# Giving the FF2 product one output bank per row tile, and re-timing the layer-norm and FFN work on the Pool, Activation, Vector and Tensor queues

A Trainium2 kernel in raw Bass, reviewed for correctness before it was run.

## The reference

~~~python
import numpy as np
import jax
import jax.numpy as jnp
def _softmax(x, axis=-1):
    return jax.nn.softmax(x, axis=axis)
def _gelu(x):
    return jax.nn.gelu(x, approximate=True)
def _silu(x):
    return jax.nn.silu(x)
def _sigmoid(x):
    return jax.nn.sigmoid(x)
def _layernorm(x, axis=-1, eps=1e-05):
    m = jnp.mean(x, axis=axis, keepdims=True)
    v = jnp.var(x, axis=axis, keepdims=True)
    return (x - m) / jnp.sqrt(v + eps)
def _scatter_add(tgt, idx, src, axis=0):
    return tgt.at[idx].add(src)
def _segment_sum(src, seg, n):
    return jax.ops.segment_sum(src, seg, n)
kernel_name = 'mk_xattn_ffn_d1_seqx_r4_bb728b'
def setup_inputs(seed: int=0):
    np.random.seed(seed)
    _w = jnp.asarray
    def _rec_inputs():
        import jax
        import jax.numpy as jnp
        _rk = jax.random.key(seed)
        x = 7.22e-05 + 1 * jax.random.normal(jax.random.fold_in(_rk, 1), (8, 512, 256), jnp.float32)
        _lenS = 512 - jax.random.randint(jax.random.fold_in(_rk, 7), (8,), 0, max(1, 512 // 4) + 1, jnp.int32)
        _lenS2 = 64 - jax.random.randint(jax.random.fold_in(_rk, 8), (8,), 0, max(1, 64 // 4) + 1, jnp.int32)
        _ctx_1024P = jax.random.normal(jax.random.fold_in(_rk, 11), (8, 16, 256), jnp.float32)
        _ctx_1024c = jax.random.dirichlet(jax.random.fold_in(_rk, 511), 0.3 * jnp.ones((16,), jnp.float32), (8, 64))
        _ctx_1024t = jnp.einsum('bsk,bkd->bsd', _ctx_1024c, _ctx_1024P)
        _ctx_1024t = _ctx_1024t * jax.lax.rsqrt(jnp.mean(jnp.square(_ctx_1024t)) + 1e-12) * 0.953939
        ctx_1024 = 4.13588e-05 + 0.999923 * (_ctx_1024t + 0.3 * jax.random.normal(jax.random.fold_in(_rk, 611), (8, 64, 256), jnp.float32))
        return (x, ctx_1024)
    x, ctx_1024 = _rec_inputs()
    def _L0_xattn_setup():
        import jax, jax.numpy as jnp
        import numpy as np
        B, S, D, DFF = (4, 512, 256, 1024)
        EPS = 1e-05
        def layernorm(x, gamma, beta):
            mu = jnp.mean(x, axis=-1, keepdims=True)
            var = jnp.var(x, axis=-1, keepdims=True)
            return (x - mu) * jax.lax.rsqrt(var + EPS) * gamma + beta
        def attention(Q, K, V, causal):
            d_k = Q.shape[-1]
            scores = jnp.einsum('bqd,bkd->bqk', Q, K) / jnp.sqrt(jnp.asarray(d_k, Q.dtype))
            if causal:
                q_len, k_len = (scores.shape[-2], scores.shape[-1])
                mask = jnp.tril(jnp.ones((q_len, k_len), dtype=bool))
                scores = jnp.where(mask[None], scores, jnp.asarray(-jnp.inf, scores.dtype))
            w = jax.nn.softmax(scores, axis=-1)
            return jnp.einsum('bqk,bkd->bqd', w, V)
        key = jax.random.key(seed)
        ks = jax.random.split(key, 12)
        sd = 0.02
        return {'y': jax.random.normal(ks[0], (B, S, D), jnp.float32), 'Z': jax.random.normal(ks[1], (B, S, D), jnp.float32), 'w1': jax.random.normal(ks[2], (D, DFF), jnp.float32) * sd, 'b1': jnp.zeros((DFF,), jnp.float32), 'w2': jax.random.normal(ks[3], (DFF, D), jnp.float32) * sd, 'b2': jnp.zeros((D,), jnp.float32), 'g1': jnp.ones((D,), jnp.float32), 'beta1': jnp.zeros((D,), jnp.float32), 'g2': jnp.ones((D,), jnp.float32), 'beta2': jnp.zeros((D,), jnp.float32), 'g3': jnp.ones((D,), jnp.float32), 'beta3': jnp.zeros((D,), jnp.float32)}
    _L0_xattn_all = _L0_xattn_setup()
    _L0_xattn_in = {k: v for k, v in _L0_xattn_all.items() if k in ('w1', 'b1', 'w2', 'b2', 'g1', 'beta1', 'g2', 'beta2', 'g3', 'beta3')}
    del _L0_xattn_all
    def _L0_ffn_setup():
        import jax, jax.numpy as jnp
        import numpy as np
        BLOCK = 16
        _GRID = jnp.array([0.0, 0.5, 1.0, 1.5, 2.0, 3.0, 4.0, 6.0], dtype=jnp.float32)
        _MID = jnp.array([0.25, 0.75, 1.25, 1.75, 2.5, 3.5, 5.0], dtype=jnp.float32)
        def fp4_quant_dequant(x):
            shape = x.shape
            xb = x.reshape(shape[:-1] + (shape[-1] // BLOCK, BLOCK))
            scale = jnp.max(jnp.abs(xb), axis=-1, keepdims=True) / 6.0
            scale = jnp.maximum(scale, jnp.float32(1e-12))
            xn = xb / scale
            idx = jnp.searchsorted(_MID, jnp.abs(xn))
            q = _GRID[idx] * jnp.sign(xn) * scale
            return q.reshape(shape)
        def fp4_linear(x, w):
            xq = fp4_quant_dequant(x)
            wq = fp4_quant_dequant(w)
            return jnp.einsum('bsk,nk->bsn', xq, wq)
        key = jax.random.key(seed)
        k1, k2, k3, k4 = jax.random.split(key, 4)
        H, I = (256, 704)
        x = jax.random.normal(k1, (4, 1024, H), dtype=jnp.float32)
        w_gate = jax.random.normal(k2, (I, H), dtype=jnp.float32) * 0.02
        w_up = jax.random.normal(k3, (I, H), dtype=jnp.float32) * 0.02
        w_down = jax.random.normal(k4, (H, I), dtype=jnp.float32) * 0.02
        return {'x': x, 'w_gate': w_gate, 'w_up': w_up, 'w_down': w_down}
    _L0_ffn_all = _L0_ffn_setup()
    _L0_ffn_in = {k: v for k, v in _L0_ffn_all.items() if k in ('w_gate', 'w_up', 'w_down')}
    del _L0_ffn_all
    return {'x': x, 'ctx_1024': ctx_1024, 'L0_xattn_w1': _L0_xattn_in['w1'], 'L0_xattn_b1': _L0_xattn_in['b1'], 'L0_xattn_w2': _L0_xattn_in['w2'], 'L0_xattn_b2': _L0_xattn_in['b2'], 'L0_xattn_g1': _L0_xattn_in['g1'], 'L0_xattn_beta1': _L0_xattn_in['beta1'], 'L0_xattn_g2': _L0_xattn_in['g2'], 'L0_xattn_beta2': _L0_xattn_in['beta2'], 'L0_xattn_g3': _L0_xattn_in['g3'], 'L0_xattn_beta3': _L0_xattn_in['beta3'], 'L0_ffn_w_gate': _L0_ffn_in['w_gate'], 'L0_ffn_w_up': _L0_ffn_in['w_up'], 'L0_ffn_w_down': _L0_ffn_in['w_down']}
def reference(x, ctx_1024, L0_xattn_w1, L0_xattn_b1, L0_xattn_w2, L0_xattn_b2, L0_xattn_g1, L0_xattn_beta1, L0_xattn_g2, L0_xattn_beta2, L0_xattn_g3, L0_xattn_beta3, L0_ffn_w_gate, L0_ffn_w_up, L0_ffn_w_down):
    import jax
    import jax.numpy as jnp
    def _L0_xattn_ref(y, Z, w1, b1, w2, b2, g1, beta1, g2, beta2, g3, beta3):
        import jax, jax.numpy as jnp
        import numpy as np
        B, S, D, DFF = (4, 512, 256, 1024)
        EPS = 1e-05
        def layernorm(x, gamma, beta):
            mu = jnp.mean(x, axis=-1, keepdims=True)
            var = jnp.var(x, axis=-1, keepdims=True)
            return (x - mu) * jax.lax.rsqrt(var + EPS) * gamma + beta
        def attention(Q, K, V, causal):
            d_k = Q.shape[-1]
            scores = jnp.einsum('bqd,bkd->bqk', Q, K) / jnp.sqrt(jnp.asarray(d_k, Q.dtype))
            if causal:
                q_len, k_len = (scores.shape[-2], scores.shape[-1])
                mask = jnp.tril(jnp.ones((q_len, k_len), dtype=bool))
                scores = jnp.where(mask[None], scores, jnp.asarray(-jnp.inf, scores.dtype))
            w = jax.nn.softmax(scores, axis=-1)
            return jnp.einsum('bqk,bkd->bqd', w, V)
        sa = attention(y, y, y, causal=True)
        y = layernorm(y + sa, g1, beta1)
        ca = attention(y, Z, Z, causal=False)
        y = layernorm(y + ca, g2, beta2)
        h = jax.nn.relu(jnp.einsum('bsd,df->bsf', y, w1) + b1)
        ff = jnp.einsum('bsf,fd->bsd', h, w2) + b2
        y = layernorm(y + ff, g3, beta3)
        return y
    def _L0_ffn_ref(x, w_gate, w_up, w_down):
        import jax, jax.numpy as jnp
        import numpy as np
        BLOCK = 16
        _GRID = jnp.array([0.0, 0.5, 1.0, 1.5, 2.0, 3.0, 4.0, 6.0], dtype=jnp.float32)
        _MID = jnp.array([0.25, 0.75, 1.25, 1.75, 2.5, 3.5, 5.0], dtype=jnp.float32)
        def fp4_quant_dequant(x):
            shape = x.shape
            xb = x.reshape(shape[:-1] + (shape[-1] // BLOCK, BLOCK))
            scale = jnp.max(jnp.abs(xb), axis=-1, keepdims=True) / 6.0
            scale = jnp.maximum(scale, jnp.float32(1e-12))
            xn = xb / scale
            idx = jnp.searchsorted(_MID, jnp.abs(xn))
            q = _GRID[idx] * jnp.sign(xn) * scale
            return q.reshape(shape)
        def fp4_linear(x, w):
            xq = fp4_quant_dequant(x)
            wq = fp4_quant_dequant(w)
            return jnp.einsum('bsk,nk->bsn', xq, wq)
        gate = fp4_linear(x, w_gate)
        y = fp4_linear(x, w_up)
        h = jax.nn.silu(gate) * y
        return fp4_linear(h, w_down)
    x = x + _L0_xattn_ref(_layernorm(x, axis=-1), ctx_1024, L0_xattn_w1, L0_xattn_b1, L0_xattn_w2, L0_xattn_b2, L0_xattn_g1, L0_xattn_beta1, L0_xattn_g2, L0_xattn_beta2, L0_xattn_g3, L0_xattn_beta3)
    x = x + _L0_ffn_ref(_layernorm(x, axis=-1), L0_ffn_w_gate, L0_ffn_w_up, L0_ffn_w_down)
    return x
_drawn_inputs = setup_inputs
def setup_inputs(seed=0):
    import zlib
    import numpy as np
    out = dict(_drawn_inputs(seed))
    spreads = {'L0_xattn_b1': (0.0, 0.359),
     'L0_xattn_b2': (0.0, 0.1),
     'L0_xattn_g1': (1.0, 0.2),
     'L0_xattn_beta1': (0.0, 0.1),
     'L0_xattn_g2': (1.0, 0.2),
     'L0_xattn_beta2': (0.0, 0.1),
     'L0_xattn_g3': (1.0, 0.2),
     'L0_xattn_beta3': (0.0, 0.1)}
    factors = {'L0_ffn_w_gate': 3.829, 'L0_ffn_w_up': 3.658, 'L0_ffn_w_down': 3.625}
    for name, (base, spread) in spreads.items():
        noise = np.random.default_rng([zlib.crc32(name.encode()), seed]).standard_normal(out[name].shape)
        drawn = base * np.exp(spread * noise) if base else spread * noise
        out[name] = jnp.asarray(drawn.astype(out[name].dtype))
    for name, factor in factors.items():
        out[name] = (out[name] * factor).astype(out[name].dtype)
    return out
~~~

## The kernel before

This version passed the check below.

Parts that the change does not touch are left out, as marked.

~~~python
import concourse.bass as bass
from concourse import mybir
from contextlib import ExitStack
F32 = mybir.dt.float32
F32R = mybir.dt.float32r
ALU = mybir.AluOpType
ACT = mybir.ActivationFunctionType
AX = mybir.AxisListType
def layer_program(nc, x, ctx_in, w1, b1, w2, b2, g1, beta1, g2, beta2, g3, beta3,
                  w_gate, w_up, w_down, out):
    P = 128
    B, S, D = x.shape
    SC = ctx_in.shape[1]
    DFF = w1.shape[1]
    FI = w_gate.shape[0]
    T = 2
    ROWS = T * P
    KC = D // P
    FC = DFF // P
    HALVES = S // ROWS
    PAIRS = B * HALVES
    BLK = 16
    FB = FI // BLK
    XB = D // BLK
    GH = FI // 2
    IC = -(-FI // P)
    IW = IC * P
    TAIL = FI - (IC - 1) * P
    UN = IC
    EPS = 1e-5
    SCALE = float(D) ** -0.5
    TOP = D * SCALE
    LIFT = 2.0 ** 22
    LIFT_MIN = 2.0 ** 22 + 1.0
    SIXTH = 1.0 / 6.0
    SIXTH_UP = SIXTH * (1.0 + 3.5 * 2.0 ** -24)
    SIXTH_DOWN = SIXTH - 2.0 ** -25
    SCALE_MIN = 1e-12
    es = ExitStack()
    with es:
        def sb(name, shape, dt=F32):
            return es.enter_context(nc.sbuf_tensor(name, shape, dt))
        def sem(name):
            return es.enter_context(nc.semaphore(name))
# ... lines 45 to 135 left out
        R = es.enter_context(nc.psum_tensor("R", [P, 4 * 512], F32))
        h_abs = R[:, 0:FI]
        TR = [es.enter_context(nc.psum_tensor(f"TR{i}", [P, 512], F32)) for i in range(2)]
        O = [es.enter_context(nc.psum_tensor(f"O{i}", [P, 512], F32)) for i in range(2)]
# ... lines 140 to 179 left out
        cpv_done = sem("cpv_done")
        z2_set, y2_set = sem("z2_set"), sem("y2_set")
        n2_turned, y2T_hi_set, y2T_lo_set = sem("n2_turned"), sem("y2T_hi_set"), sem("y2T_lo_set")
        ff1_done, relu_set, h_hi_set, h_lo_set, h_lo_last = (sem(n) for n in (
            "ff1_done", "relu_set", "h_hi_set", "h_lo_set", "h_lo_last"))
        ff2_done, z3_set = sem("ff2_done"), sem("z3_set")
        xb_set, y3_set, x1_set = sem("xb_set"), sem("y3_set"), sem("x1_set")
        xq_amax, xq_div, xq_rec = sem("xq_amax"), sem("xq_div"), sem("xq_rec")
        xq_scaled, xq_abs, xq_lifted, xq_grid, xq_set = sem("xq_scaled"), sem("xq_abs"), sem("xq_lifted"), sem("xq_grid"), sem("xq_set")
        xq_turned, xqT_hi_set, xqT_lo_set = sem("xq_turned"), sem("xqT_hi_set"), sem("xqT_lo_set")
        gate_done, up_done, silu_set, h_set = sem("gate_done"), sem("up_done"), sem("silu_set"), sem("h_set")
        hq_amax, hq_div, hq_rec = sem("hq_amax"), sem("hq_div"), sem("hq_rec")
        hq_scaled, hq_abs, hq_lifted, hq_grid, hq_set = sem("hq_scaled"), sem("hq_abs"), sem("hq_lifted"), sem("hq_grid"), sem("hq_set")
        hq_turned, hqT_hi_set, hqT_lo_set = sem("hq_turned"), sem("hqT_hi_set"), sem("hqT_lo_set")
        down_done, x2_set = sem("down_done"), sem("x2_set")
        first_hi, first_lo = sem("first_hi"), sem("first_lo")
        part_amax, part_div, part_rec = sem("part_amax"), sem("part_div"), sem("part_rec")
        part_scaled, part_abs, part_lifted = sem("part_scaled"), sem("part_abs"), sem("part_lifted")
        part_grid, part_set, part_turned = sem("part_grid"), sem("part_set"), sem("part_turned")
        part_hi, part_lo = sem("part_hi"), sem("part_lo")
        x2_out = [sem(f"x2_out{i}") for i in range(2)]
        x_v = x.rearrange("b (h t p) d -> b h p t d", h=HALVES, t=T)
        out_v = out.rearrange("b (h t p) d -> b h p t d", h=HALVES, t=T)
        A, F, Q = 1, 2, 3
        FF2_CUT = 5 * FC // 8
        FF2_TURN = FC // 2
        FIRST = 3
        HEAD = 3
        FIRST_RUN = IC // 2 + 1
        DIAG, FULL = 2, 3
        TURNED = 2 * 512
        def wait(eng, s, b, h, lag, k, j):
            mul, add = HALVES * k, k * (h - lag) + j
            if isinstance(b, int):
                if mul * b + add > 0:
                    eng.wait_ge(s, min(mul * b + add, k * PAIRS))
            else:
                assert FIRST * mul + add > 0
                eng.wait_ge(s, b * mul + add)
        def wait_alone(eng, s, b, h, lag, k, j):
            wait(eng, s, b, h, lag, k, j)
            eng.sem_inc(waits_passed, 1)
        def wait_batch(eng, s, b, k, j):
            if isinstance(b, int):
                if k * b + j > 0:
                    eng.wait_ge(s, min(k * b + j, k * B))
            else:
                assert FIRST * k + j > 0
                eng.wait_ge(s, b * k + j)
        def live(b, h, lag):
            return not isinstance(b, int) or 0 <= HALVES * b + h - lag < PAIRS
        def slots(eng, slot, start, end):
            for n in range(start, HALVES * FIRST):
                slot(n // HALVES, n % HALVES)
            with eng.Fori(FIRST, B - 1) as b:
                for h in range(HALVES):
                    slot(b, h)
            for n in range(PAIRS - HALVES, end):
                slot(n // HALVES, n % HALVES)
        def blocks(ap):
            return ap.rearrange("p (n k) -> p n k", k=BLK)
        def per_block(ap, n):
            return ap.unsqueeze(2).to_broadcast([P, n, BLK])
        HALF = IC // 2 * P
        PARTS = (slice(0, HALF), slice(HALF, FI))
        PART_BLOCKS = (slice(0, HALF // BLK), slice(HALF // BLK, FB))
        TURNED_PARTS = (slice(0, HALF), slice(HALF, IW))
        def part_width(s):
            return PARTS[s].stop - PARTS[s].start
        def part_abs_bank(s):
            return TR[s][:, 0:part_width(s)]
        def part_turned_bank(s):
            return bank(2 + s)[:, 0:HALF]
        NG = 2 * UN // 3 + KC
        def w_group(g):
            if g < 4:
                return w_raw[:, 3 * g:3 * g + 3, :].rearrange("p u d -> p (u d)"), 3 * D
            return wd_raw[:, g - 4, :], FI
        W_BASE = (0, 1024, 0, 1024, 1024, 0)
        def w_dest(g, hi):
            src = R[:, W_BASE[g]:W_BASE[g] + IW]
            if g < 4:
                m, u = g // 2, 3 * (g % 2)
                dst = (gu_hi if hi else gu_lo)[:, :, m, P * u:P * (u + 3)]
                return dst, src.rearrange("p (c r) -> p c r", c=KC)
            dst = (wd_hi if hi else wd_lo)[:, :, P * (g - 4):P * (g - 3)]
            return dst, src.rearrange("p (c r) -> p c r", c=IC)
        def w_upper(act, g):
            dst, src = w_dest(g, True)
# ... lines 269 to 272 left out
        def _(sp):
# ... lines 274 to 281 left out
            def load_ffn(w, m, w_in):
                UF = (UN - 1) * P
# ... lines 284 to 300 left out
            for raw, f0, f1 in w2_raw:
                sp.dma_start(raw, w2[P * f0:P * f1, :].rearrange("(c p) d -> p c d", p=P)).then_inc(w2_in, 16)
            sp.dma_start(wd_raw[:], w_down.rearrange("(c p) f -> p c f", p=P)).then_inc(wd_in, 16)
            load_row(g3, g3_row, rows3_in)
            load_row(beta3, beta3_row, rows3_in)
            sp.dma_start(x_res[0][:], x_v[0, 0]).then_inc(xres_in[0], 16)
            def slot(b, h):
# ... lines 308 to 322 left out
                if live(b, h, Q + 1):
                    for t in range(T):
                        wait_alone(sp, x2_set, b, h, Q + 1, T, t + 1)
                        sp.dma_start(out_v[b - 2, h, :, t, :], x2[:, t, :]).then_inc(x2_out[t], 16)
            slots(sp, slot, 0, PAIRS + Q + 2)
# ... lines 328 to 330 left out
        def _(pool):
# ... lines 332 to 360 left out
            def shift2_row_set():
                pool.wait_ge(rows2_in, 16 * 3)
                pool.tensor_tensor(shift2_row[:], beta2_row[:], b2_row[:], ALU.add).then_inc(shift2_set, 1)
                pool.wait_ge(shift2_set, 1)
            def after_shift(i, b, h, lag):
                wait(pool, ln_shift[i], b, h, lag, 1, 1)
            def power(i, b, h, lag, ts):
                k = T // len(ts)
                t0 = ts[0]
# ... lines 370 to 385 left out
            def context_values(b):
                wait_batch(pool, ctx_rows_in, b, 32, 32)
                wait_batch(pool, ctx_lo_set, b, 1, 0)
                pool.tensor_tensor(ctx_vals[:], ctx_rows[:], beta1_row[:], ALU.add).then_inc(ctx_vals_set, 1)
            def masks(b, h):
                wait_alone(pool, exp_diag, b, h, 0, 1, 1)
                v = e_diag[:, P:3 * P].rearrange("p (i q) -> p i q", i=2)
                pool.affine_select(out=v, in_=v, compare_op=ALU.is_ge, fill=0.0, base=0,
                                   pattern=[[0, 2], [1, P]], channel_multiplier=-1).then_inc(masked, 1)
            def h_lower_last(b, h):
                wait(pool, h_hi_set, b, h, F, 4, 4)
                pool.tensor_tensor(hT_lo[:, 6:8, :], hT[:, 6:8, :], hT_hi[:, 6:8, :].bitcast(F32),
                                   ALU.subtract).then_inc(h_lo_last, 1)
            def residual(b, h):
                pool.wait_ge(xres_in[h], b * 16)
                wait(pool, x1_set, b, h, F + 1, T, T)
                for t in range(T):
                    pool.tensor_tensor(xb[:, t, :], x_res[h][:, t, :], beta3_row[:],
                                       ALU.add).then_inc(xb_set, 1)
            def y_rows(b, h, norm1, t):
                if norm1:
                    gain_rows(b, h, A, t, 1, z1, y1[:, t, :], g1_row, y1_set)
                else:
                    gain_rows(b, h, F, t, 2, z2, y2[t][:], g2_row, y2_set)
            def slot(b, h):
                a, f, q = live(b, h, A), live(b, h, F), live(b, h, Q)
                f1, q1 = live(b, h, Q), live(b, h, Q + 1)
                front = live(b, h, 0)
                g = h - 1
                if f1:
                    gamma3(b, g, 0)
                    x1_sum(b, g, 0)
                    power(3, b, g, F, (1,))
                if q1:
                    unscale_h(b, g, 1)
                if f1:
                    power(4, b, g, F, (0,))
                    if isinstance(b, int) and HALVES * b + h == Q:
                        w_unscaled(5)
                    gamma3(b, g, 1)
                    x1_sum(b, g, 1)
                if a:
                    power(1, b, h, A, (0, 1))
                if f1:
                    scale_x(b, g, 0)
                    power(4, b, g, F, (1,))
                    unscale_x(b, g, 0)
                    scale_x(b, g, 1)
                if front:
                    masks(b, h)
                if f1:
                    unscale_x(b, g, 1)
                if a:
                    y_rows(b, h, True, 0)
                    y_rows(b, h, True, 1)
                if f:
                    y_rows(b, h, False, 0)
                    y_rows(b, h, False, 1)
                    residual(b, h)
                if front and h == 0:
                    context_values(b)
                if q:
                    scale_h(b, h, 0)
                if f:
                    h_lower_last(b, h)
                if live(b, h + 1, 0):
                    power(0, b, h + 1, 0, (0, 1))
                if a:
                    power(2, b, h, A, (0, 1))
                if q:
                    unscale_h(b, h, 0)
                if f and not a:
                    return
                if q:
                    scale_h(b, h, 1)
                if f:
                    power(3, b, h, F, (0,))
            def gamma3(b, h, t):
                wait(pool, ln_out[3], b, h, F, T, t + 1)
                pool.tensor_tensor(z3[:, t, :], z3[:, t, :], g3_row[:], ALU.mult).then_inc(y3_set, 1)
            def x1_sum(b, h, t):
                wait(pool, y3_set, b, h, F, T, t + 1)
                wait(pool, xb_set, b, h, F, T, t + 1)
                wait(pool, x2_set, b, h, Q + 1, T, t + 1)
                pool.tensor_tensor(x1[(h - F) % 2][:, t, :], z3[:, t, :], xb[:, t, :], ALU.add).then_inc(x1_set, 1)
            def scale_x(b, h, t):
                wait(pool, xq_rec, b, h, F, T, t + 1)
# ... lines 473 to 489 left out
            def tail(b, h):
                g = h - 1
                power(3, b, g, F, (0,))
                power(4, b, g, F, (0,))
                pool.wait_ge(ln_shift[4], 1)
                scale_h(b, g, 1)
                scale_x(b, g, 0)
                power(3, b, g, F, (1,))
                unscale_x(b, g, 0)
                power(4, b, g, F, (1,))
                pool.wait_ge(ln_shift[4], 2)
                scale_x(b, g, 1)
# ... lines 502 to 558 left out
        def _(act):
# ... lines 560 to 576 left out
            def w2_upper(i):
                raw, f0, f1 = w2_raw[i]
                act.wait_ge(w2_in, 16 * 2)
                act.activation(w2_hi[:, f0:f1, :], raw, ACT.Copy).then_inc(w2_hi_set, 1)
            def shift2_upper():
                act.wait_ge(shift2_set, 1)
# ... lines 583 to 617 left out
            def relu_upper(b, h, js):
                for j in js:
                    wait(act, relu_set, b, h, F, FC, 2 * j + 2)
                    act.activation(hT_hi[:, 2 * j:2 * j + 2, :], hT[:, 2 * j:2 * j + 2, :],
                                   ACT.Copy).then_inc(h_hi_set, 1)
            def hT_upper(b, h, t):
                wait(act, hq_turned, b, h, Q, T, t + 1)
                act.activation(hqT_hi[:, t, :], R[:, TURNED:TURNED + IW], ACT.Copy).then_inc(hqT_hi_set, 1)
# ... lines 626 to 668 left out
            def cp_upper(b, h):
                wait(act, cp_turned, b, h, A, 1, 1)
                act.activation(cpT[:], TR[1][:, 0:ROWS], ACT.Copy).then_inc(cp_hi_set, 1)
            def slot(b, h):
                a, f, q = live(b, h, A), live(b, h, F), live(b, h, Q)
                f1, q1 = live(b, h, Q), live(b, h, Q + 1)
                front = live(b, h, 0)
                early = isinstance(b, int) and HALVES * b + h == Q
                g = h - 1
                if f1:
                    norm(3, b, g, F, 0, T, z3[:, 0, :], z3[:, 0, :])
                if f:
                    y2T_upper(b, h)
                if front:
                    norm_x(b, h)
                if f1:
                    norm(3, b, g, F, 1, T, z3[:, 1, :], z3[:, 1, :])
                if q1:
                    hT_upper(b, g, 1)
                if early:
                    w_upper(act, 4)
                if front:
                    copy_y0T(b, h)
                if a:
                    norm(1, b, h, A, 0, 1, z1[:, 0, :], z1[:, 0, :])
                    norm(1, b, h, A, 1, 1, z1[:, 1, :], z1[:, 1, :])
                if early:
                    relu(b, h, (0, 1))
                if f1:
                    abs_x(b, g, 0)
                if f and not early:
                    relu(b, h, (0, 1))
                if front:
                    exp_scores(b, h)
# ... lines 703 to 705 left out
                if f:
                    relu_upper(b, h, (0,))
                if f1:
                    abs_x(b, g, 1)
                if f:
# ... lines 711 to 734 left out
                if q:
                    silu(b, h, 1, (0, 1))
                    abs_h(b, h, 0)
                if f and not a:
                    return
                if q:
# ... lines 741 to 863 left out
        def _(pe):
# ... lines 865 to 930 left out
            def gate_up(b, h, t, s):
                if s == 0:
                    wait(pe, xqT_hi_set, b, h, Q, T, t + 1)
                    wait(pe, xqT_lo_set, b, h, Q, T, t + 1)
                if t == 0 and s == 0:
                    wait(pe, relu_set, b, h, F, FC, FC // 2)
                elif t == 0:
                    wait(pe, relu_set, b, h, F, FC, FC)
                else:
                    wait(pe, h_set, b, h, Q, 2 * T, s + 1)
                for m, done in ((0, gate_done), (1, up_done)):
# ... lines 942 to 967 left out
                q0 = ROWS * h
                if h == 1:
                    for key in keys:
                        for c in range(KC):
                            last = mm(bank(FULL)[:, ROWS * key:ROWS * (key + 1)], y0T[:, c, P * key:P * (key + 1)],
                                      y0T[:, c, q0:q0 + ROWS], start=(c == 0), stop=(c == KC - 1))
                    if keys[-1] == T - 1:
                        last.then_inc(scores_full, 1)
            def values(b, h, t):
                half = 1 - h
                if t == 0:
                    wait(pe, masked, b, h, A, 1, 1)
                    if half == 1:
                        wait_batch(pe, exp_full, b, 1, 0)
                    wait(pe, z2_set, b, h, F, T, T)
                else:
                    wait(pe, z3_set, b, h, F + 1, T, T)
                lhs = []
                if half == 1:
                    lhs += [(key, e_full[:, ROWS * key + P * t:ROWS * key + P * (t + 1)]) for key in range(T)]
                lhs.append((T * half, e_diag[:, 2 * P + P * t:3 * P + P * t]))
                if t == 1:
                    lhs.append((T * half + 1, e_diag[:, P:2 * P]))
                for i, (key, e) in enumerate(lhs):
                    last = mm(O[t][:, 0:D + 1], e, y0[:, key, :], start=(i == 0), stop=(i == len(lhs) - 1))
                last.then_inc(pv_done, 1)
            def ff1(b, h, fs):
                if fs[0] == 0:
                    wait(pe, y2T_hi_set, b, h, F, 1, 1)
                    wait(pe, y2T_lo_set, b, h, F, 1, 1)
                    wait(pe, hq_grid, b, h, Q + 1, T, T)
                elif fs[0] == FC // 2:
                    wait(pe, hqT_lo_set, b, h, Q + 1, T, T)
                    wait(pe, exp_diag, b, h, 0, 1, 1)
                    if h == 1:
                        wait_batch(pe, exp_full, b, 1, 1)
                for f in fs:
                    o = bank(f // 2)[:, ROWS * (f % 2):ROWS * (f % 2 + 1)]
                    cols = slice(P * f, P * (f + 1))
# ... lines 1007 to 1012 left out
            def turn_hq(b, h, t):
                wait(pe, hq_set, b, h, Q, T, t + 1)
                if t == 0:
                    wait(pe, h_set, b, h, Q, 2 * T, 2 * T)
                else:
                    wait(pe, hqT_lo_set, b, h, Q, T, 1)
                for i in range(IC):
# ... lines 1020 to 1028 left out
                o = O[t][:, 0:D]
                for i in range(i0, i1):
                    hi, lo = hqT_hi[:, t, P * i:P * (i + 1)], hqT_lo[:, t, P * i:P * (i + 1)]
                    mm(o, hi, wd_hi[:, i, :], start=(i == 0), stop=False)
                    mm(o, hi, wd_lo[:, i, :], start=False, stop=False)
                    last = mm(o, lo, wd_hi[:, i, :], start=False, stop=(i == IC - 1))
                if i1 == IC:
                    last.then_inc(down_done, 1)
            def ff2(b, h, t, fs):
                if t == 0:
                    n = fs[-1] // 2 + 1
                    wait(pe, h_hi_set, b, h, F, 4, n)
                    wait(pe, h_lo_set, b, h, F, 3, min(n, 3))
                    if n == 4:
                        wait(pe, h_lo_last, b, h, F, 1, 1)
                    if fs[0] == 0:
                        wait(pe, x2_set, b, h, Q + 1, T, T)
                else:
                    wait(pe, z3_set, b, h, F, T, 1)
                o = O[1][:, 0:D]
                if fs[0] == 0:
                    mm(o, ones[:], shift_parts[:], start=True, stop=False)
                for f in fs:
                    hi, lo = hT_hi[:, f, P * t:P * (t + 1)], hT_lo[:, f, P * t:P * (t + 1)]
                    mm(o, hi, w2_hi[:, f, :], start=False, stop=False)
                    mm(o, hi, w2_lo[:, f, :], start=False, stop=False)
                    last = mm(o, lo, w2_hi[:, f, :], start=False, stop=(f == FC - 1))
                if f == FC - 1:
                    last.then_inc(ff2_done, 1)
            def cross_values(b, h):
                wait(pe, cp_hi_set, b, h, A, 1, 1)
                wait(pe, cp_lo_set, b, h, A, 1, 1)
                if h == 1:
                    wait_batch(pe, ctx_hi_set, b, 1, 1)
                    wait_batch(pe, ctx_lo_set, b, 1, 1)
                wait(pe, x2_set, b, h, Q + 1, T, 1)
                for t in range(T):
                    o = O[0][:, D * t:D * (t + 1)]
# ... lines 1067 to 1101 left out
            def slot(b, h):
# ... lines 1103 to 1108 left out
                if a:
                    values(b, h, 1)
                if q1:
                    down(b, h - 1, 0)
                if f:
                    ready_for_ff1(b, h)
                    ff1(b, h, (0,))
                if isinstance(b, int) and HALVES * b + h == Q:
                    w_turn(4, FC, HEAD, 0)
                if q1:
                    turn_hq(b, h - 1, 1)
                if front:
# ... lines 1121 to 1127 left out
                if a:
                    turn_z1(b, h)
                if isinstance(b, int) and HALVES * b + h == Q:
                    w_turn(5, FC + FC // 2, 0, 0)
                if q1:
                    down(b, h - 1, 1)
                if f:
# ... lines 1135 to 1141 left out
                if q:
                    ready_for_gate_up(b, h)
                    gate_up(b, h, 0, 0)
                    turn_xq(b, h, 1)
                if a:
                    turn_cross(b, h)
                if q:
                    gate_up(b, h, 0, 1)
                    gate_up(b, h, 1, 0)
                if a:
                    cross_values(b, h)
                if q:
                    gate_up(b, h, 1, 1)
                if f:
                    ready_for_ff2(b, h)
                    ff2(b, h, 0, range(FC))
                    ff2(b, h, 1, range(FF2_TURN))
                if q:
                    turn_hq(b, h, 0)
                if front and h == 0:
                    turn_context(b)
                if f:
                    ff2(b, h, 1, range(FF2_TURN, FC))
            def last_gate_up(b, h, t, s):
                if s == 0:
                    wait(pe, xqT_hi_set, b, h, Q, T, t + 1)
                    wait(pe, xqT_lo_set, b, h, Q, T, t + 1)
                if t > 0:
                    wait(pe, h_set, b, h, Q, 2 * T, s + 1)
                for m, done in ((0, gate_done), (1, up_done)):
                    o = bank(2 * s + m)[:, 0:part_width(s)]
# ... lines 1173 to 1178 left out
            def split_turn(b, h):
                wait(pe, hq_set, b, h, Q, T, T)
                wait(pe, z3_set, b, h, F, T, T)
                for i in range(IC):
                    o, k = (TR[1], i) if i < IC // 2 else (O[1], i - IC // 2)
                    last = turn(o[:, P * k:P * (k + 1)], hq[:, 1, P * i:P * (i + 1)])
                last.then_inc(hq_turned, 1)
# ... lines 1186 to 1198 left out
            def part_down(b, h, s):
                pe.wait_ge(part_hi, s + 1)
                pe.wait_ge(part_lo, s + 1)
                wait(pe, x2_set, b, h, Q + 1, T, T)
                o = O[1][:, 0:D]
                for i in range(IC // 2 * s, IC // 2 * (s + 1)):
# ... lines 1205 to 1210 left out
            def tail(b, h):
# ... lines 1212 to 1228 left out
                part_turn(b, h, 0)
                wait(pe, x2_set, b, h, Q + 1, T, 1)
                down(b, h, 0)
                part_turn(b, h, 1)
# ... lines 1233 to 1285 left out
        def _(dve):
# ... lines 1287 to 1313 left out
            def w_lift(g):
                width, r = w_group(g)[1], g % 2
                dve.wait_ge(wq_abs, g + 1)
                v.scalar_tensor_tensor(hs[:, r, 0:width], ha[:, r, 0:width], LIFT_MIN, hs[:, r, 0:width],
                                       ALU.max, ALU.add).then_inc(wq_lifted, 1)
            def w_drop(g):
                width, r = w_group(g)[1], g % 2
# ... lines 1321 to 1346 left out
            def b1_folded():
                dve.wait_ge(b1_turned, 1)
                v.tensor_tensor(b1_fold[:], TR[0][:, 0:FC], b1_col, ALU.add).then_inc(b1_fold_set, 1)
            def shift2_lower():
                dve.wait_ge(shift_hi_set, 2)
                v.tensor_tensor(shift_parts[32:33, :], shift2_row[32:33, :], f32(shift_parts[32:33, :]),
                                ALU.subtract).then_inc(shift_parts_set, 1)
            def stats(i, b, h, lag, t, src):
                v.bn_stats(st[i][:, t, 0:6], src[:, t, :]).then_inc(ln_stat[i], 1)
            def aggregate(i, b, h, lag, t):
                wait_alone(dve, ln_stat[i], b, h, lag, T, t + 1)
                v.bn_aggr(mv[i][:, t, :], st[i][:, t, :]).then_inc(ln_aggr[i], 1)
            def shift(i, b, h, lag, ts):
                k, t0, n = T // len(ts), ts[0], len(ts)
                wait(dve, ln_rstd[i], b, h, lag, k, t0 // n + 1)
# ... lines 1362 to 1382 left out
            def h_reciprocal(b, h, t):
                wait(dve, hq_div, b, h, Q, T, t + 1)
                v.reciprocal(h_rec[:, t, 0:FB], h_div[:, t, 0:FB]).then_inc(hq_rec, 1)
            def x_max(b, h, t):
                wait(dve, ln_out[4], b, h, F, T, t + 1)
                block_max(t, XB, xn[:, t, :], x_amax, xq_amax)
# ... lines 1389 to 1394 left out
            def h_lift(b, h, t):
                wait(dve, hq_abs, b, h, Q, T, t + 1)
                v.scalar_tensor_tensor(hs[:, t, 0:FI], h_abs, LIFT_MIN, hs[:, t, 0:FI],
                                       ALU.max, ALU.add).then_inc(hq_lifted, 1)
            def h_drop(b, h, t):
                wait(dve, hq_lifted, b, h, Q, T, t + 1)
# ... lines 1401 to 1403 left out
            def x_lift(b, h, t):
                wait(dve, xq_abs, b, h, F, T, t + 1)
                v.scalar_tensor_tensor(xs[:, t, :], xa[:, t, :], LIFT_MIN, xs[:, t, :],
                                       ALU.max, ALU.add).then_inc(xq_lifted, 1)
            def x_drop(b, h, t):
                wait(dve, xq_lifted, b, h, F, T, t + 1)
# ... lines 1410 to 1419 left out
                                    f32(hT_hi[:, 2 * j:2 * j + 2, :]), ALU.subtract).then_inc(h_lo_set, 1)
            def hT_lower(b, h, t):
                wait(dve, hqT_hi_set, b, h, Q, T, t + 1)
                v.tensor_tensor(hqT_lo[:, t, :], R[:, TURNED:TURNED + IW], f32(hqT_hi[:, t, :]),
                                ALU.subtract).then_inc(hqT_lo_set, 1)
            def down_add(b, h, t):
                wait(dve, down_done, b, h, Q, T, t + 1)
                store_wait(b, h, t)
                v.tensor_tensor(x2[:, t, :], O[t][:, 0:D], x1[(h - Q) % 2][:, t, :], ALU.add).then_inc(x2_set, 1)
            def store_wait(b, h, t):
                wait(dve, x2_out[t], b, h, Q + 1, 16, 16)
            def ff_sum(b, h, t):
                wait(dve, ff2_done, b, h, F, T, t + 1)
                wait(dve, y2_set, b, h, F, T, t + 1)
                wait(dve, x1_set, b, h, F + 1, T, t + 1)
                v.tensor_tensor(z3[:, t, :], O[1][:, 0:D], y2[t][:], ALU.add).then_inc(z3_set, 1)
            def x1_stats(b, h, t):
                wait(dve, x1_set, b, h, F, T, t + 1)
                stats(4, b, h, F, t, x1[(h - F) % 2])
            def z3_stats(b, h, t):
                wait(dve, z3_set, b, h, F, T, t + 1)
                stats(3, b, h, F, t, z3)
            def x_norm(b, h, t):
                wait(dve, ln_rstd[4], b, h, F, T, t + 1)
                i = (h - F) % 2
                v.tensor_scalar(xn[:, t, :], x1[i][:, t, :], mv[4][:, t, 0:1], rs[4][:, t:t + 1],
                                ALU.subtract, ALU.mult).then_inc(ln_out[4], 1)
            def cross_sum(b, h):
                wait(dve, cpv_done, b, h, A, 1, 1)
                wait(dve, crec_set, b, h, A, 1, 1)
                wait(dve, y1_set, b, h, A, T, T)
                wait(dve, y2_set, b, h, F, T, T)
                for t in range(T):
                    v.scalar_tensor_tensor(z2[:, t, :], O[0][:, D * t:D * (t + 1)], crec[:, t:t + 1],
                                           y1[:, t, :], ALU.mult, ALU.add).then_inc(z2_set, 1)
            def y2T_lower(b, h):
                wait(dve, y2T_hi_set, b, h, F, 1, 1)
# ... lines 1457 to 1461 left out
            def self_sum(b, h, t):
                half = 1 - h
                wait(dve, rsum1_set, b, h, A, T, t + 1)
                v.scalar_tensor_tensor(z1[:, t, :], O[t][:, 0:D], rsum1[:, t:t + 1],
                                       y0[:, T * half + t, 0:D], ALU.mult, ALU.add).then_inc(z1_set, 1)
            def cross_max(b, h):
                wait(dve, cross_scores, b, h, A, 1, 1)
# ... lines 1469 to 1477 left out
            def ctx_lower(b):
                wait_batch(dve, ctx_hi_set, b, 1, 1)
                v.scalar_tensor_tensor(ctx_lo[:], ctx_vals[:], 2.0, f32(ctx_hi[:]),
                                       ALU.mult, ALU.subtract).then_inc(ctx_lo_set, 1)
            def x_stats(b, h):
                par = h % 2
                dve.wait_ge(xin_in[par], (b + h // 2) * 16 + 16)
                wait(dve, ln_out[0], b, h, 1, T, T)
                for t in range(T):
                    stats(0, b, h, 0, t, x_in[par])
            def slot(b, h):
                front = live(b, h + 1, 0)
                a, f, q = live(b, h, A), live(b, h, F), live(b, h, Q)
                f1, q1 = live(b, h, Q), live(b, h, Q + 1)
                g = h - 1
                if f1:
                    z3_stats(b, g, 1)
                    aggregate(3, b, g, F, 1)
                if a:
                    self_part(b, h, 0)
                if q1:
                    h_lift(b, g, 1)
                    h_drop(b, g, 1)
                if f:
                    y2T_lower(b, h)
                if isinstance(b, int) and HALVES * b + h == Q:
                    w_lift(5)
                    w_drop(5)
                if f1:
                    shift(3, b, g, F, (1,))
                    x1_stats(b, g, 0)
                    aggregate(4, b, g, F, 0)
                if isinstance(b, int) and HALVES * b + h == Q:
                    w_lower(4)
                if a:
                    self_part(b, h, 1)
                    self_stats(b, h)
                if f1:
                    x_norm(b, g, 0)
                    x_max(b, g, 0)
                if q1:
                    hT_lower(b, g, 1)
                if f1:
                    x_scale(b, g, 0)
                    x_reciprocal(b, g, 0)
                if a:
                    shift(1, b, h, A, (0, 1))
                if f1:
                    x1_stats(b, g, 1)
                    aggregate(4, b, g, F, 1)
                    x_lift(b, g, 0)
                    x_drop(b, g, 0)
                    x_norm(b, g, 1)
                    x_max(b, g, 1)
                    x_scale(b, g, 1)
                    x_reciprocal(b, g, 1)
                if q1:
                    down_add(b, g, 0)
                if f:
                    h_lower(b, h, (0,))
                if f1:
                    x_lift(b, g, 1)
                    x_drop(b, g, 1)
                if isinstance(b, int) and HALVES * b + h == Q:
                    w_lower(5)
                if a:
# ... lines 1544 to 1546 left out
                if f:
                    h_lower(b, h, (1,))
                if q1:
                    down_add(b, g, 1)
                if h == 1 and live(b, h, 1):
                    ctx_lower(b)
                if front:
# ... lines 1554 to 1568 left out
                if front:
                    aggregate(0, b, h + 1, 0, 0)
                    aggregate(0, b, h + 1, 0, 1)
                if a:
                    cross_sum(b, h)
# ... lines 1574 to 1602 left out
            def scaled_sum(b, h, t):
# ... lines 1604 to 1606 left out
                v.scalar_tensor_tensor(x1[(h - F) % 2][:, t, :], z3[:, t, :], rs[3][:, t:t + 1], xb[:, t, :],
                                       ALU.mult, ALU.add).then_inc(x1_set, 1)
            def rows_lift(b, h, t):
                wait(dve, hq_abs, b, h, Q, T, t + 1)
                v.scalar_tensor_tensor(hs[:, t, 0:FI], ha[:, t, 0:FI], LIFT_MIN, hs[:, t, 0:FI],
                                       ALU.max, ALU.add).then_inc(hq_lifted, 1)
            def rows_drop(b, h, t):
                wait(dve, hq_lifted, b, h, Q, T, t + 1)
# ... lines 1615 to 1641 left out
            def part_lift(s):
                dve.wait_ge(part_abs, s + 1)
                v.scalar_tensor_tensor(hs[:, 1, PARTS[s]], part_abs_bank(s), LIFT_MIN, hs[:, 1, PARTS[s]],
                                       ALU.max, ALU.add).then_inc(part_lifted, 1)
            def part_drop(s):
                dve.wait_ge(part_lifted, s + 1)
# ... lines 1648 to 1744 left out
            def cross_stats(b, h):
                wait(dve, z2_set, b, h, A, T, T)
                stats(2, b, h, A, 0, z2)
                stats(2, b, h, A, 1, z2)
# ... lines 1749 to 1825 left out
_INS = ["x", "ctx_1024", "L0_xattn_w1", "L0_xattn_b1", "L0_xattn_w2", "L0_xattn_b2", "L0_xattn_g1",
        "L0_xattn_beta1", "L0_xattn_g2", "L0_xattn_beta2", "L0_xattn_g3", "L0_xattn_beta3",
        "L0_ffn_w_gate", "L0_ffn_w_up", "L0_ffn_w_down"]
def kernel(**inputs):
# ... lines 1830 to 1835 left out
    for name in _INS:
        a = _np.ascontiguousarray(inputs[name])
        arrays[f"in_{name}"] = a
        args.append(nc.dram_tensor(f"in_{name}", a.shape, _mybir.dt.from_np(a.dtype), kind="ExternalInput").ap())
    out = nc.dram_tensor("out", arrays["in_x"].shape, _mybir.dt.float32, kind="ExternalOutput").ap()
# ... lines 1841 to 1844 left out
~~~

## The change

The second feed-forward matmul used `O[1]` for both row tiles, so tile 1 could not start until the Vector engine had emptied tile 0. `ff2_bank` now gives each tile its own bank, except in the first FF2 slot, with new waits to protect `O[0]` between `cross_values`, FF2 and the next slot's `values`. `FF2_TURN` grows to 6 chunks, and tile 0 is split at `FF2_CUT` so that it can start before the last hidden chunks are ready. On the other engines, the tile-1 work of layer norm 3 moves later, so that self-attention, hq and y2T work come first.

~~~diff
--- before.py
+++ after.py
@@ -201,9 +201,9 @@
         x_v = x.rearrange("b (h t p) d -> b h p t d", h=HALVES, t=T)
         out_v = out.rearrange("b (h t p) d -> b h p t d", h=HALVES, t=T)
         A, F, Q = 1, 2, 3
         FF2_CUT = 5 * FC // 8
-        FF2_TURN = FC // 2
+        FF2_TURN = 3 * FC // 4
         FIRST = 3
         HEAD = 3
         FIRST_RUN = IC // 2 + 1
         DIAG, FULL = 2, 3
@@ -237,8 +237,11 @@
             for n in range(PAIRS - HALVES, end):
                 slot(n // HALVES, n % HALVES)
         def blocks(ap):
             return ap.rearrange("p (n k) -> p n k", k=BLK)
+        def ff2_bank(b, h, t):
+            first = isinstance(b, int) and HALVES * b + h == F
+            return O[1 if first else t][:, 0:D]
         def per_block(ap, n):
             return ap.unsqueeze(2).to_broadcast([P, n, BLK])
         HALF = IC // 2 * P
         PARTS = (slice(0, HALF), slice(HALF, FI))
@@ -414,20 +417,20 @@
                 g = h - 1
                 if f1:
                     gamma3(b, g, 0)
                     x1_sum(b, g, 0)
-                    power(3, b, g, F, (1,))
                 if q1:
                     unscale_h(b, g, 1)
                 if f1:
                     power(4, b, g, F, (0,))
+                    power(3, b, g, F, (1,))
                     if isinstance(b, int) and HALVES * b + h == Q:
                         w_unscaled(5)
+                if a:
+                    power(1, b, h, A, (0, 1))
+                if f1:
                     gamma3(b, g, 1)
                     x1_sum(b, g, 1)
-                if a:
-                    power(1, b, h, A, (0, 1))
-                if f1:
                     scale_x(b, g, 0)
                     power(4, b, g, F, (1,))
                     unscale_x(b, g, 0)
                     scale_x(b, g, 1)
@@ -443,12 +446,12 @@
                     y_rows(b, h, False, 1)
                     residual(b, h)
                 if front and h == 0:
                     context_values(b)
+                if f:
+                    h_lower_last(b, h)
                 if q:
                     scale_h(b, h, 0)
-                if f:
-                    h_lower_last(b, h)
                 if live(b, h + 1, 0):
                     power(0, b, h + 1, 0, (0, 1))
                 if a:
                     power(2, b, h, A, (0, 1))
@@ -680,12 +683,12 @@
                 if f:
                     y2T_upper(b, h)
                 if front:
                     norm_x(b, h)
+                if q1:
+                    hT_upper(b, g, 1)
                 if f1:
                     norm(3, b, g, F, 1, T, z3[:, 1, :], z3[:, 1, :])
-                if q1:
-                    hT_upper(b, g, 1)
                 if early:
                     w_upper(act, 4)
                 if front:
                     copy_y0T(b, h)
@@ -979,8 +982,9 @@
                     wait(pe, masked, b, h, A, 1, 1)
                     if half == 1:
                         wait_batch(pe, exp_full, b, 1, 0)
                     wait(pe, z2_set, b, h, F, T, T)
+                    wait(pe, z3_set, b, h, F + 1, T, 1)
                 else:
                     wait(pe, z3_set, b, h, F + 1, T, T)
                 lhs = []
                 if half == 1:
@@ -1040,13 +1044,16 @@
                     wait(pe, h_hi_set, b, h, F, 4, n)
                     wait(pe, h_lo_set, b, h, F, 3, min(n, 3))
                     if n == 4:
                         wait(pe, h_lo_last, b, h, F, 1, 1)
-                    if fs[0] == 0:
-                        wait(pe, x2_set, b, h, Q + 1, T, T)
-                else:
-                    wait(pe, z3_set, b, h, F, T, 1)
-                o = O[1][:, 0:D]
+                first = isinstance(b, int) and HALVES * b + h == F
+                if fs[0] == 0:
+                    if t == 1 and first:
+                        wait(pe, z3_set, b, h, F, T, 1)
+                    if t == 0 and not first and live(b, h, A):
+                        wait(pe, z2_set, b, h, A, T, T)
+                    wait(pe, x2_set, b, h, Q + 1, T, t + 1)
+                o = ff2_bank(b, h, t)
                 if fs[0] == 0:
                     mm(o, ones[:], shift_parts[:], start=True, stop=False)
                 for f in fs:
                     hi, lo = hT_hi[:, f, P * t:P * (t + 1)], hT_lo[:, f, P * t:P * (t + 1)]
@@ -1153,9 +1160,10 @@
                 if q:
                     gate_up(b, h, 1, 1)
                 if f:
                     ready_for_ff2(b, h)
-                    ff2(b, h, 0, range(FC))
+                    ff2(b, h, 0, range(FF2_CUT))
+                    ff2(b, h, 0, range(FF2_CUT, FC))
                     ff2(b, h, 1, range(FF2_TURN))
                 if q:
                     turn_hq(b, h, 0)
                 if front and h == 0:
@@ -1431,9 +1439,9 @@
             def ff_sum(b, h, t):
                 wait(dve, ff2_done, b, h, F, T, t + 1)
                 wait(dve, y2_set, b, h, F, T, t + 1)
                 wait(dve, x1_set, b, h, F + 1, T, t + 1)
-                v.tensor_tensor(z3[:, t, :], O[1][:, 0:D], y2[t][:], ALU.add).then_inc(z3_set, 1)
+                v.tensor_tensor(z3[:, t, :], ff2_bank(b, h, t), y2[t][:], ALU.add).then_inc(z3_set, 1)
             def x1_stats(b, h, t):
                 wait(dve, x1_set, b, h, F, T, t + 1)
                 stats(4, b, h, F, t, x1[(h - F) % 2])
             def z3_stats(b, h, t):
@@ -1489,11 +1497,8 @@
                 front = live(b, h + 1, 0)
                 a, f, q = live(b, h, A), live(b, h, F), live(b, h, Q)
                 f1, q1 = live(b, h, Q), live(b, h, Q + 1)
                 g = h - 1
-                if f1:
-                    z3_stats(b, g, 1)
-                    aggregate(3, b, g, F, 1)
                 if a:
                     self_part(b, h, 0)
                 if q1:
                     h_lift(b, g, 1)
@@ -1503,22 +1508,24 @@
                 if isinstance(b, int) and HALVES * b + h == Q:
                     w_lift(5)
                     w_drop(5)
                 if f1:
-                    shift(3, b, g, F, (1,))
+                    z3_stats(b, g, 1)
                     x1_stats(b, g, 0)
+                    aggregate(3, b, g, F, 1)
                     aggregate(4, b, g, F, 0)
                 if isinstance(b, int) and HALVES * b + h == Q:
                     w_lower(4)
                 if a:
                     self_part(b, h, 1)
                     self_stats(b, h)
                 if f1:
+                    shift(3, b, g, F, (1,))
                     x_norm(b, g, 0)
-                    x_max(b, g, 0)
                 if q1:
                     hT_lower(b, g, 1)
                 if f1:
+                    x_max(b, g, 0)
                     x_scale(b, g, 0)
                     x_reciprocal(b, g, 0)
                 if a:
                     shift(1, b, h, A, (0, 1))
~~~

## The check

The check is the build for the chip, then a run in the instruction-level simulator with its race detector on. The run must end, and the outputs must be finite and agree with the reference within bounds. The ways it can end:

A. it passes
B. a data race: two accesses to the same memory (SBUF, PSUM or DRAM) that nothing orders, a PSUM bank conflict among them
C. a semaphore race: a wait that different increments can meet, or an increment or clear that is not ordered with a wait and can change what the wait sees
D. deadlock or hang: instructions wait on each other for ever, whether the build finds the cycle, the simulator stops, or the run times out
E. NaN or inf turns up in an output or on the way
F. wrong values: finite, but they differ from the reference by more than the check allows
G. a read of memory that was never written or still holds another tile's data, or an access out of bounds
H. the build refuses the kernel: no space, an operand or instruction that the hardware rules do not allow, or a check of the builder such as low-precision accumulation
I. the chip stops the program with an error

## The review, before the run

Slots are numbered n = 2b + h. With `A, F, Q = 1, 2, 3`, slot n runs FF2 for pair n-2, the `f1` work for pair n-3 and the `q1` work for pair n-4.

**Bank O[0].**
- `cross_values` fills the bank, then FF2 tile 0 overwrites it. The new `wait(pe, z2_set, b, h, A, T, T)` holds FF2 until `cross_sum` has read it.
- The next slot's `values(…, 0)` now waits `z3_set, F + 1, T, 1`, which is the `ff_sum` read of pair n-3.
- Slot 17 has no `values`, so `down` meets FF2's old output there. The old PE order put `turn_hq(…, 0)` behind a wait on `ff_sum` tile 0. So `hT_lower` must follow that `ff_sum` on the Vector queue, and a `down` that waits for `hqT_lo_set` is ordered too. The waits of `down` are not shown.
- The bank used by `turn_context` is not shown either, which leaves a small risk.

**Bank O[1].** Tile 1 waits for `x2_set` at count 2 of pair n-4, after `down_add`. In the first slot both tiles stay in `O[1]`, and tile 1 waits for `z3_set`. Safe.

**Split at FF2_CUT.** `range(5)` gives n = 3, which covers chunks 0 to 5. `range(5, 8)` gives n = 4 and adds `h_lo_last`. Only f = 0 opens the accumulation and only f = 7 closes it. Safe.

**Fori asserts.** `z3_set` gives 12 - 6 + 1 = 7 and `x2_set` gives 12 - 8 + 1 = 5. Both are positive.

**Pool order.** `power(3, …, (1,))` needs `aggregate(3, …, 1)`, which needs no later Pool work. `gamma3` for tile 1 now follows `power(1)`, which needs only `self_stats`. Safe.

**Steady-state Vector and Activation order.** `hT_upper` needs `turn_hq`, which needs `unscale_h` and, behind it, `h_drop`; all come earlier. `norm(3, …, 1)` needs `shift(3, …, (1,))`, which needs the `power(3)` above and `self_part` tile 1. No cycle appears for n > 3.

**Slot n = 3, where the last weight groups are finished.** This is the place that deserves the least trust. Here b = 1, h = 1, g = 0, so `early` and the Vector test `HALVES * b + h == Q` hold. `f1` is live with pair 0, and `q1` is dead.

The Activation queue runs:
1. `norm(3, b, g, F, 1, T, …)`
2. `w_upper(act, 4)`

The norm applies the shift, so it needs `ln_shift[3]`. The count is 4·1 + 2·(0 - 2) + 2 = 2, so the wait is real. The first increment comes from tile 0 in slot 2. The second comes only from `shift(3, b, g, F, (1,))` in this slot.

The Vector queue now runs:
1. `z3_stats`, `x1_stats`, `aggregate(3)`, `aggregate(4)`
2. `w_lower(4)`
3. `self_part(b, h, 1)`, `self_stats`
4. `shift(3, b, g, F, (1,))`

`w_lower(4)` forms the low part as the source minus the high part, so it must wait for `w_upper(4)`. Its body is hidden, but every other hi/lo pair here works that way, for example `hT_lower` waiting on `hqT_hi_set`.

The cycle is:
- Vector `w_lower(4)` waits for Activation `w_upper(4)`.
- `w_upper(4)` stands behind `norm(3, …, 1)` in Activation order.
- That norm waits for `ln_shift[3]` ≥ 2.
- The increment comes from `shift(3, …, (1,))`, which stands behind `w_lower(4)` in Vector order.

Before the change, `shift(3, …, (1,))` stood ahead of `w_lower(4)`, so no cycle existed. Moving `hT_upper` does not help, because `w_upper(4)` still follows the norm. Both queues are in-order; the Trainium skill's PSUM page describes the Scalar and Vector queues as strict FIFO. Nothing can pass the blocked wait, so Pool and PE stall soon after.

Slots 0 to 2 run essentially as before, so no earlier failure is visible. The residual doubt is the hidden wait lines in `norm` and `w_lower`.

Chances: A 5%, B 4%, C 1%, D 87%, E 0.5%, F 1%, G 0.5%, H 0.5%, I 0.5%.

Forecast: D.

## The result

The version deadlocked.

~~~text
DeadlockException: Deadlock detected!
simulate(): machine quiescent with 15 timeline(s) still parked — deadlock:
  core 0 I-1190: parked on SemWait { wait: SyncWait { sync_type: semaphore, id: 166, ant_name: Some("ln_shift3"), wait_mode: sem_ge_imm, wait_value: Some(2), wait_reg: None }, receive_overhead_ns: 8 }
  core 0 I-1192: parked on DeviceAcquire { device: Engine { engine: Activation, component: WAIT_STAGE }, role: OTHER, parts: DeviceParts { mask: 65535, mode: 0 } }
  core 0 I-1194: parked on DeviceAcquire { device: Engine { engine: Activation, component: WAIT_STAGE }, role: OTHER, parts: DeviceParts { mask: 65535, mode: 0 } }
  core 0 I-1196: parked on DeviceAcquire { device: Engine { engine: Activation, component: WAIT_STAGE }, role: OTHER, parts: DeviceParts { mask: 65535, mode: 0 } }
  core 0 I-2470: parked on SemWait { wait: SyncWait { sync_type: semaphore, id: 141, ant_name: Some("wq_lo"), wait_mode: sem_ge_imm, wait_value: Some(5), wait_reg: None }, receive_overhead_ns: 12 }
  core 0 I-389: parked on SemWait { wait: SyncWait { sync_type: semaphore, id: 153, ant_name: Some("ln_aggr1"), wait_mode: sem_ge_imm, wait_value: Some(6), wait_reg: None }, receive_overhead_ns: 35 }
  core 0 I-391: parked on DeviceAcquire { device: Engine { engine: Pool, component: WAIT_STAGE }, role: OTHER, parts: DeviceParts { mask: 65535, mode: 0 } }
  core 0 I-393: parked on DeviceAcquire { device: Engine { engine: Pool, component: WAIT_STAGE }, role: OTHER, parts: DeviceParts { mask: 65535, mode: 0 } }
  core 0 I-5404: parked on SemWait { wait: SyncWait { sync_type: semaphore, id: 140, ant_name: Some("wq_hi"), wait_mode: sem_ge_imm, wait_value: Some(5), wait_reg: None }, receive_overhead_ns: 7 }
  core 0 I-5406: parked on DeviceAcquire { device: Engine { engine: DVE, component: WAIT_STAGE }, role: OTHER, parts: DeviceParts { mask: 65535, mode: 0 } }
  core 0 I-5408: parked on DeviceAcquire { device: Engine { engine: DVE, component: WAIT_STAGE }, role: OTHER, parts: DeviceParts { mask: 65535, mode: 0 } }
  core 0 I-5410: parked on DeviceAcquire { device: Engine { engine: DVE, component: WAIT_STAGE }, role: OTHER, parts: DeviceParts { mask: 65535, mode: 0 } }
  core 0 I-5411: parked on DeviceAcquire { device: Engine { engine: DVE, component: WAIT_STAGE }, role: OTHER, parts: DeviceParts { mask: 65535, mode: 0 } }
  core 0 I-5413: parked on DeviceAcquire { device: Engine { engine: DVE, component: WAIT_STAGE }, role: OTHER, parts: DeviceParts { mask: 65535, mode: 0 } }
[cut]
~~~

## The repair

A later version passed the same check. Against the failing version:

~~~diff
--- before.py
+++ after.py
@@ -680,22 +680,22 @@
                 g = h - 1
                 if f1:
                     norm(3, b, g, F, 0, T, z3[:, 0, :], z3[:, 0, :])
                 if f:
                     y2T_upper(b, h)
                 if front:
                     norm_x(b, h)
                 if q1:
                     hT_upper(b, g, 1)
+                if early:
+                    w_upper(act, 4)
                 if f1:
                     norm(3, b, g, F, 1, T, z3[:, 1, :], z3[:, 1, :])
-                if early:
-                    w_upper(act, 4)
                 if front:
                     copy_y0T(b, h)
                 if a:
                     norm(1, b, h, A, 0, 1, z1[:, 0, :], z1[:, 0, :])
                     norm(1, b, h, A, 1, 1, z1[:, 1, :], z1[:, 1, :])
                 if early:
                     relu(b, h, (0, 1))
                 if f1:
                     abs_x(b, g, 0)
~~~

## Why

**Where it happens.** The deadlock falls in slot n = 3, that is b = 1, h = 1, g = 0. There Activation's `early` holds, and so does the Vector test `HALVES * b + h == Q`. It is also the first slot with `f1` live, for pair 0.

**Code order on the two queues.**
- Activation has `norm(3, b, g, F, 1, T, …)` first and `w_upper(act, 4)` later.
- Vector in the failing version has `w_lower(4)` first, then `self_part(b, h, 1)` and `self_stats(b, h)`, and then `shift(3, b, g, F, (1,))`.

**Who waits for whom.**
1. Activation is parked on `ln_shift3` ≥ 2. The helper `wait` gives that number for tile 1: mul = 2·2 = 4, add = 2·(0 − 2) + 2 = −2, and 4·1 − 2 = 2. The norm of tile 0 stands earlier on the queue and has been passed. The missing increment is the one from `shift(3, b, g, F, (1,))`.
2. Vector is parked on `wq_hi` ≥ 5. This fits `w_lower(4)` waiting for g + 1, the form that `w_lift` shows with `dve.wait_ge(wq_abs, g + 1)`. The shift stands behind it.
3. The fifth `wq_hi` increment would come from `w_upper(act, 4)`, which stands behind the parked norm.

Each queue's first wait is answered only by an instruction behind the other queue's first wait.

**The other stuck engines are victims.** Pool waits for `ln_aggr1` ≥ 6. That is `power(1, b, h, A, (0, 1))`: 4·1 + 2·(1 − 1) + 2 = 6. Those aggregates belong to layer norm 1, so they sit in or next to `self_stats`, behind `w_lower(4)`. Pool had already got past `power(3, b, g, F, (1,))`, so the shift's own input was not what was missing. The wait on `wq_lo` ≥ 5 is most likely the Tensor engine waiting for `w_lower(4)` to finish, whether for its result or for the bank that it reads.

**The causing lines.** The change moved `shift(3, b, g, F, (1,))` from above `w_lower(4)` to below `self_stats`. Before that, Vector gave the shift first, the norm ran, and `w_upper(4)` followed. The norm already stood ahead of `w_upper(4)` in the passing version. Only together with the Vector move did that order close a cycle.

**The repair.** It moves the `if early: w_upper(act, 4)` lines above the `f1` norm of tile 1. `w_upper(4)` then no longer depends on the shift. It can satisfy `wq_hi` ≥ 5, Vector passes `w_lower(4)` and reaches the shift, and the norm gets its second increment. This cures the fault: one edge of the cycle is gone, and no wait was weakened.

The repair has no other hunk. The FF2 banks (`ff2_bank`, the new `z2_set`, `z3_set` and `x2_set` waits), `FF2_TURN`, the split at `FF2_CUT`, the Pool moves and the `hT_upper` move all stayed, and that version passed. None of them is on the cycle. Putting the shift between `aggregate(4, b, g, F, 0)` and `w_lower(4)` should also break the cycle (not run). Its old place, above `aggregate(4, b, g, F, 0)`, would not do alone: the moved `power(3, b, g, F, (1,))` stands behind `power(4, b, g, F, (0,))` on Pool, which by the pattern of `power(1, b, h, A, (0, 1))` needs that aggregate.

**Not settled.** The bodies of `norm`, `w_upper`, `w_lower`, `shift` and `self_stats` are wholly or partly in the left-out lines, so the link from each semaphore to its function rests on names, counts and the repair. One of the 15 parked timelines is cut off. Which Tensor instruction waits on `wq_lo` is not shown.

## On a chip

It would hang a chip too: the Scalar and Vector queues are strict FIFO (the Trainium skill's PSUM page), and the cycle lies in the program's own semaphore waits, which no timing can satisfy. The Trainium skill's "Debugging Trainium Hangs" names an unsatisfiable set of waits as a cause of kernel hangs; no chip run is shown.

## The review in hindsight

The forecast was right, and so was the cycle. The deciding step was to take slot n = 3 separately, where the conditional weight work and the first `f1` work meet, and to write the two queues' orders side by side. The review computed the value 2 for `ln_shift[3]`, which is the value in the message. From the hi/lo pattern of `hT_lower` it inferred the hidden wait of `w_lower(4)` on `w_upper(4)`, which the parked `wq_hi` ≥ 5 bears out. It also foresaw that Pool and PE would stall as a consequence.

The review did not name the semaphores on which those two would park. For Pool the printed order was enough: `power(1, b, h, A, (0, 1))` needs `self_stats`, which stands behind `w_lower(4)`. That would have marked Pool as a victim in advance. It does not affect the verdict. The bank arguments for `O[0]` and `O[1]` beyond the first FF2 slot were not tested by this failing run, but the repaired version keeps that code and passed.

## What to carry to other kernels

When a producer is moved later on one in-order queue, list every wait it now stands behind. For each, find the instruction that satisfies the wait, then look at what stands ahead of that instruction on its own queue. Do this separately for slots with conditional one-off work: the steady-state order here had no such cycle, and the deadlock existed only in the slot where `w_lower(4)` and `w_upper(act, 4)` appear. In a deadlock report, separate the waits that form the cycle from the engines merely starved by it.
